# A change to a kernel

A Trainium2 kernel in raw Bass. Each change is traced through the code before it is run; then its result is given, and at the end why.

## The inputs

From the reference program:

~~~python
kernel_name = 'mk_cond_seq_d4_seqx_r8_6e42ae'
~~~

The reference program's inputs, by name, type and shape:

~~~text
x: float32 [32, 32, 256]
itok_B_1_2: int32 [32]
itok_B_17_1546: int32 [32]
_lenS: int32 [32]
L0_cond_W_down: float32 [3, 256, 128]
L0_cond_b_down: float32 [3, 128]
L0_cond_W_up: float32 [3, 128, 256]
L0_cond_b_up: float32 [3, 256]
L0_cond_gamma: float32 [3, 256]
L0_cond_beta: float32 [3, 256]
L1_cond_Wq: float32 [256, 256]
L1_cond_Wk: float32 [256, 256]
L1_cond_Wv: float32 [256, 256]
L1_cond_Wp: float32 [256, 256]
L1_cond_bp: float32 [256]
L1_cond_cW1: float32 [256, 1024]
L1_cond_cb1: float32 [1024]
L1_cond_cW2: float32 [1024, 256]
L1_cond_cb2: float32 [256]
L1_cond_mW1: float32 [512, 1024]
L1_cond_mb1: float32 [1024]
L1_cond_mW2: float32 [1024, 256]
L1_cond_mb2: float32 [256]
L2_cond_W_down: float32 [3, 256, 128]
L2_cond_b_down: float32 [3, 128]
L2_cond_W_up: float32 [3, 128, 256]
L2_cond_b_up: float32 [3, 256]
L2_cond_gamma: float32 [3, 256]
L2_cond_beta: float32 [3, 256]
L3_cond_W_down: float32 [3, 256, 128]
L3_cond_b_down: float32 [3, 128]
L3_cond_W_up: float32 [3, 128, 256]
L3_cond_b_up: float32 [3, 256]
L3_cond_ln_w: float32 [3, 256]
L3_cond_ln_b: float32 [3, 256]
~~~

## The kernel

This version passes the check below. Parts that the changes do not touch are left out, as marked.

~~~python
from contextlib import ExitStack
import concourse.bass as bass
from concourse import mybir
F32 = mybir.dt.float32
F32R = mybir.dt.float32r
I32 = mybir.dt.int32
U32 = mybir.dt.uint32
ALU = mybir.AluOpType
ACT = mybir.ActivationFunctionType
X_AXIS = mybir.AxisListType.X
P = 128
B, S, D = 32, 32, 256
N = B * S
R = 3
KD = D // P
HID = 4 * D
JT = HID // P
HALF = N // 2
G = HALF // P
WB = P // S
WIN = N // P
# ... lines 22 to 31 stand in the diff
BD, GAMMA0, BETA0, GAMMA2, BETA2 = (0, 1, 2), 3, 5, 7, 9
PER_ROLE = 11
BP = PER_ROLE * R
CB1, CB2 = BP + KD, BP + KD + JT
MB1, MB2 = CB2 + KD, CB2 + KD + JT
ROWS = MB2 + KD
# ... lines 38 to 45 stand in the diff
def row_column(c):
    return FULL + c - MESSY[0] if c in MESSY else full_column(c)
def role_columns(c):
# ... lines 49 to 51 left out
def place_of(layer, c):
    return ORDER[layer].index(c)
def like_done(layer, c):
    return 1 + sum((d in MESSY) == (c in MESSY) for d in ORDER[layer][:place_of(layer, c)])
def passes_of(layer):
    return [(c, column) for c in ORDER[layer] for column in role_columns(c)]
def pass_of(layer, c):
    return [n for n, (d, _) in enumerate(passes_of(layer)) if d == c]
# ... lines 60 to 64 left out
def plan():
    return [
        ("warm", 10), ("fold_transpose", 0), ("fold_transpose", 1), ("warm", 3), ("order",), ("fold_transpose", 2),
        ("pick_vecs",), ("spread",), ("fold", 0, 0), ("first_hot",), ("fold", 0, 1), ("sort_rest",), ("fold_low", 0),
        ("fold", 1, 0), ("chunk_vecs",), ("vectors",), ("load", 0, 0), ("fold", 1, 1), ("load", 0, 1),
        ("down", 0, 0), ("fold_low", 1), ("down", 0, 1), ("sort_codes",), ("up", 0, 0), ("up", 0, 1), ("load", 0, 2),
        ("load", 0, 3), ("center", 0, 0), ("rest",), ("center", 0, 1), ("down", 0, 2), ("load", 0, 6),
        ("load", 0, 7), ("up", 0, 2), ("turn", 0, 0), ("late_biases",), ("weights", 0, 0), ("seq_vecs",),
        ("center", 0, 2), ("down", 0, 3), ("down", 0, 6), ("load", 0, 4), ("up", 0, 3), ("turn", 0, 1),
        ("down", 0, 7), ("center", 0, 3), ("turn", 0, 2), ("up", 0, 6), ("up", 0, 7), ("turn", 0, 3),
        ("center", 0, 6), ("split", 0, 0), ("load", 0, 5), ("down", 0, 4), ("down", 0, 5), ("turn", 0, 6),
        ("token_tables",), ("center", 0, 7), ("project", 0, 0), ("weights", 0, 1), ("up", 0, 4), ("center", 0, 4),
        ("turn", 0, 7), ("split", 1, 0), ("project", 0, 1), ("up", 0, 5), ("turn", 0, 4), ("scores", 0), ("codes",),
        ("values", 0, 0), ("center", 0, 5), ("values", 0, 1), ("probs", 0), ("turn", 0, 5), ("split", 1, 1),
        ("mix", 0), ("project", 1, 0), ("weights", 1), ("weights", 2), ("project", 1, 1), ("values", 1, 0),
        ("scores", 1), ("values", 1, 1), ("hidden", 0, 0), ("hidden", 0, 1), ("probs", 1), ("hidden", 0, 2),
# ... lines 81 to 103 stand in the diff
    with ExitStack() as ctx:
        at = [(nc.sbuf_base + 31) // 32 * 32]
        def place(name, shape, dt, offset=None):
# ... lines 107 to 116 left out
        bank = [ctx.enter_context(nc.psum_tensor(f"bank{b}", [P, 512], F32)) for b in range(8)]
# ... lines 118 to 204 left out
        zB = [place(f"zB{i}", [P, KD, P], F32) for i in range(XSLOTS)]
        hB = [place(f"hB{i}", [P, 2, P], F32) for i in range(XSLOTS)]
        yB = [place(f"yB{i}", [P, D], F32) for i in range(YSLOTS)]
        statsA = place("statsA", [P, YSLOTS, 9], F32)
        mvA = place("mvA", [P, YSLOTS, 3], F32)
        statsB = place("statsB", [P, YSLOTS, 9], F32)
        mvB = place("mvB", [P, YSLOTS, 3], F32)
# ... lines 212 to 229 left out
        ao = [[place(f"ao{h}_{x}", [P, KD, HALF], F32R) for x in "hl"] for h in range(2)]
# ... lines 231 to 255 left out
        mw1 = [place(f"mw1_{x}", [P, 2 * KD, HID], F32R) for x in "hl"]
# ... lines 257 to 267 left out
        wdA_in = [sem(f"wdA_in{i}") for i in range(WSLOTS)]
        wuA_in = [sem(f"wuA_in{i}") for i in range(WSLOTS)]
        wdB_in = [sem(f"wdB_in{i}") for i in range(WSLOTS)]
        wuB_in = [sem(f"wuB_in{i}") for i in range(WSLOTS)]
        wd_last_in = {key: sem(f"wd_last_in{key[0]}_{key[1]}") for key in last_at}
        wu_last_in = {key: sem(f"wu_last_in{key[0]}_{key[1]}") for key in last_at}
# ... lines 274 to 279 left out
        out_done = [sem(f"out_done{i}") for i in range(YSLOTS)]
# ... lines 281 to 297 left out
        w_ready = sem("w_ready")
# ... lines 299 to 313 left out
        normB_ready = sem("normB_ready")
# ... lines 315 to 319 left out
        hB_ready = sem("hB_ready")
        hA_raw = sem("hA_raw")
        hB_raw = sem("hB_raw")
        hA_kept = sem("hA_kept")
        hB_kept = sem("hB_kept")
# ... lines 325 to 333 left out
        zB_rest = sem("zB_rest")
        downB_ps = sem("downB_ps")
        upB_ps = sem("upB_ps")
        varB_ready = sem("varB_ready")
        rstdB_ready = sem("rstdB_ready")
        out_ready = sem("out_ready")
        last_done = sem("last_done")
# ... lines 341 to 353 left out
        g_high = sem("g_high")
        g_ready = sem("g_ready")
        outer_ps = sem("outer_ps")
        cms_full_ready = sem("cms_full_ready")
        cms_high = sem("cms_high")
# ... lines 359 to 364 stand in the diff
            found = []
            for n in pass_of(layer, c):
                if (layer, n) in last_at:
                    found.append((wd_last[layer, n], wu_last[layer, n], wd_last_in[layer, n], wu_last_in[layer, n], 16))
                    continue
                kind, i = home(layer, n)
                down, up, down_in, up_in = (wdA, wuA, wdA_in, wuA_in) if kind == "A" else (wdB, wuB, wdB_in, wuB_in)
                s = i % WSLOTS
                found.append((down[s], up[s], down_in[s], up_in[s], 16 * (i // WSLOTS + 1)))
            return found
        def like_a(layer, c):
            return like_done(layer, c) + ((len(MESSY) if c in MESSY else FULL) if layer else 0)
        def chain_bank(layer, c):
# ... lines 378 to 385 stand in the diff
            return 2 + j % (3 if phase < 3 else 2)
        def x1_done(c):
            return (x1_rest, like_done(0, c)) if c in MESSY else (x1_window, KD * like_done(0, c))
# ... lines 389 to 395 stand in the diff
        def rows(w, t):
            return a[w][t * P:(t + 1) * P, :]
# ... lines 398 to 401 left out
        def tiled(slot):
            return stage[slot][:, :].rearrange("p (k n) -> p k n", n=D)
        def square(w):
            return tiled("qkvp".index(w) // 2)[:, KD * ("qkvp".index(w) % 2):KD * ("qkvp".index(w) % 2 + 1), :]
# ... lines 406 to 410 left out
        for t in range(2 * KD):
            pieces.append((rows("L1_cond_mW1", t), wide, [w[:, t, :] for w in mw1]))
# ... lines 413 to 415 left out
            return (p + 2) % STAGE, p // STAGE + 1
        def load_row(eng, c, j):
# ... lines 418 to 424 stand in the diff
        @block.sync
        def _(sp):
            sp.dma_start(roles_i[:, :], a["itok_B_1_2"].partition_broadcast(P)).then_inc(ids_in, 16)
            sp.dma_start(square("k"), a["L1_cond_Wk"].rearrange("(k p) n -> p k n", p=P)).then_inc(square_in["k"], 16)
            sp.dma_start(role_col_i[:, 1:2], a["itok_B_17_1546"].rearrange("(b o) -> b o", o=1)).then_inc(codes_in, 16)
            def piece(p):
                slot, _ = filling(p)
                src, view, _ = pieces[p]
                if p == 1:
                    sp.wait_ge(wT_ps, 2)
                elif p == 2:
                    sp.wait_ge(fold_ps, KD)
                elif p > 2:
                    sp.wait_ge(w_ready, p - STAGE + 1)
                sp.dma_start(view(slot), src).then_inc(stage_in[slot], 16)
            role = {}
            def load_roles(columns):
                _, values = nc.values_load_multi_w_load_instructions(
# ... lines 443 to 451 left out
            def adapter_weights(layer, n):
                c, column = passes_of(layer)[n]
                kind, i = home(layer, n)
                slot = i % WSLOTS
                down, up, down_in, up_in = (wdA, wuA, wdA_in, wuA_in) if kind == "A" else (wdB, wuB, wdB_in, wuB_in)
                if i >= WSLOTS:
                    user, m = USERS[kind][i - WSLOTS]
                    if user == 3:
                        sp.wait_ge(upB_ps, place_of(3, passes_of(3)[m][0]) + 1)
                    else:
                        sp.wait_ge(upA_ps, lane_a(user, passes_of(user)[m][0]) + 1)
                fetch(layer, role[column], down[slot], up[slot], down_in[slot], up_in[slot])
            sp.wait_ge(constants, 3)
            for m, w in enumerate(("L0_cond_b_up", "L2_cond_b_up", "L3_cond_b_up")):
                sp.dma_start(bu_rows[0:2 * R, m, :],
                             a[w].unsqueeze(0).to_broadcast([2, R, D])).then_inc(bu_late_in if m else bu_in, 16)
            sp.dma_start(square("p"), a["L1_cond_Wp"].rearrange("(k p) n -> p k n", p=P)).then_inc(square_in["p"], 16)
# ... lines 469 to 473 left out
            sp.wait_ge(chunks_ready, 1)
            load_roles(range(FULL))
            for n in range(PASSES):
                if passes_of(0)[n] == (MESSY[0], FULL):
                    sp.wait_ge(rest_roles_ready, 1)
                    load_roles(range(FULL, PASSES))
                adapter_weights(0, n)
                if n == PASSES - 1:
                    piece(1)
            for name, w in (("gamma3", "L3_cond_ln_w"), ("beta3", "L3_cond_ln_b")):
                sp.dma_start(table[name][:, :, :], a[w].partition_broadcast(P)).then_inc(tables_in, 16)
            piece(2)
            piece(3)
            for n in range(WSLOTS):
                adapter_weights(2, n)
                adapter_weights(3, n)
            for p in range(4, len(pieces)):
                piece(p)
            sp.wait_ge(w_ready, len(pieces))
# ... lines 493 to 505 stand in the diff
        @block.tensor
        def _(pe):
            read = [None] * 8
            def take(b, done, value):
                if read[b]:
                    pe.wait_ge(*read[b])
                read[b] = (done, value)
            def split_matmul(dst, w, x, first, last):
                pe.matmul(dst, w[0], x[0], start=first, stop=False)
                pe.matmul(dst, w[0], x[1], start=False, stop=False)
                return pe.matmul(dst, w[1], x[0], start=False, stop=last)
            def keep_warm(n):
                pe.wait_ge(warm_ready, 1)
                for _ in range(n):
# ... lines 520 to 575 left out
            def load(layer, c):
# ... lines 577 to 580 left out
                take(b, xA_ready, n + 1)
# ... lines 582 to 584 left out
                tr.then_inc(xT_ps, 1)
            def down(layer, c):
                b = chain_bank(layer, c)
# ... lines 588 to 603 stand in the diff
                    pe.matmul(bank[b][:, m * P:(m + 1) * P], x[:, m, :], ident[:, :], start=(m == 0), stop=False,
                              is_transpose=True, skip_group_check=True)
                pe.matmul(bank[b][:, 0:D], hot[:, c, :], bu[:, (0, 2, 3).index(layer), :], start=False, stop=True,
                          skip_group_check=True)
                for part, (wd, _, w_in, _, filled) in enumerate(weights_of(layer, c)):
                    pe.wait_ge(w_in, filled)
                    for k in range(KD):
                        mm = pe.matmul(bank[b][:, D + part * P:D + (part + 1) * P], wd[:, k, :], x[:, k, :],
                                       start=False, stop=(k == KD - 1), skip_group_check=True)
                mm.then_inc(done, 1)
            def up(layer, c):
# ... lines 615 to 621 stand in the diff
                    h, done = hA[i % XSLOTS], upA_ps
                turns = weights_of(layer, c)
                for part, (_, wu, _, w_in, filled) in enumerate(turns):
                    pe.wait_ge(w_in, filled)
                    mm = pe.matmul(dst, h[:, part, :], wu[:, :], start=False, stop=(part == len(turns) - 1),
                                   skip_group_check=True)
                mm.then_inc(done, 1)
            def turn(layer, c):
                b, i = turn_bank(layer, c), lane_a(layer, c)
                if layer == 0:
                    take(b, *x1_done(c))
# ... lines 633 to 655 left out
            def scores(h):
                pe.wait_ge(y_ready, KD * (h + 1))
                take(SCORE_BANKS[h], dots_copied, 2 * (h + 1))
                for n in range(G):
                    for k in range(KD):
                        mm = pe.matmul(bank[SCORE_BANKS[h]][:, n * P:(n + 1) * P], y_T[:, k, n * P:(n + 1) * P],
                                       x1T[:, k, h * HALF + n * P:h * HALF + (n + 1) * P],
                                       start=(k == 0), stop=(k == KD - 1))
                mm.then_inc(scores_ps, 1)
            def mix(h):
                pe.wait_ge(values_ready, 2 * (h + 1))
                pe.wait_ge(probs_ready, h + 1)
                for m in range(KD):
                    take(m, ao_ready, KD * h + m + 1)
                    for n in range(G):
# ... lines 671 to 680 stand in the diff
                    w, x = cw1, [(ao[h], k) for k in range(KD)]
                else:
                    pe.wait_ge(w_ready, 8)
# ... lines 684 to 689 stand in the diff
            def outer(phase, part):
                w = cw2 if phase < 2 else mw2
                final = phase - 2 + part // 4
                base = 2 * (part // 4)
                if part % 4 == 0:
                    for m in range(KD):
                        if phase < 2:
                            take(m, cms_full_ready, KD * phase + m + 1)
                        else:
                            take(base + m, x2_ready, KD * final + m + 1)
                    pe.wait_ge(w_ready, 4 if phase < 2 else 10)
                width = HALF if phase < 3 else HALF // 2
                lo = width * (part // 4)
                for q in range(JT // 2) if phase < 3 else (part % 4,):
                    tiles = (2 * q, 2 * q + 1)
                    pe.wait_ge(g_ready, phase * JT + tiles[-1] + 1)
                    for m in range(KD):
                        for k in tiles:
                            mm = split_matmul(bank[base + m][:, 0:width], [v[:, k, m * P:(m + 1) * P] for v in w],
                                              [v[:, k, lo:lo + width] for v in g], k == 0, k == JT - 1)
                        if k == JT - 1:
                            mm.then_inc(outer_ps, 1)
# ... lines 712 to 718 stand in the diff
        @block.scalar
        def _(act):
            act.dma_start(role_col_i[:, 0:1], a["itok_B_1_2"].rearrange("(b o) -> b o", o=1)).then_inc(ids_in, 16)
# ... lines 722 to 755 left out
            def load(layer, c):
# ... lines 757 to 760 left out
                if n >= XSLOTS:
                    act.wait_ge(downA_ps, n - XSLOTS + 1)
                act.copy(xA[n % XSLOTS][:, :, :].rearrange("p k n -> p (k n)"),
# ... lines 764 to 773 stand in the diff
                    if i >= XSLOTS:
                        act.wait_ge(upA_ps, i - XSLOTS + 1)
                    dst, done, raw = hA[i % XSLOTS], hA_ready, hA_raw
                kind = (0, 2, 3).index(layer)
                if c not in MESSY:
                    act.activation(dst[:, 0, :], bank[chain_bank(layer, c)][:, D:D + P], ACT.Gelu,
                                   bias=chunk_vecs[:, BD[kind], full_column(c):full_column(c) + 1]).then_inc(done, 1)
                    return
                for part in range(2):
                    n = (c - MESSY[0]) * WB + part * (WB - 1)
                    ins = act.activation(dst[:, part, :], bank[chain_bank(layer, c)][:, D + part * P:D + (part + 1) * P],
                                         ACT.Gelu, bias=seq_vecs[:, BD[kind], n:n + 1])
                ins.then_inc(raw, 1)
            def turn0(c):
# ... lines 788 to 790 left out
                for m in range(KD):
                    src = bank[turn_bank(0, c)][:, m * P:(m + 1) * P]
                    ins = act.activation(x1T[:, m, c * P:(c + 1) * P], src, ACT.Identity,
                                         bias=chunk_vecs[:, BETA0 + m, full_column(c):full_column(c) + 1],
                                         scale=chunk_vecs[:, GAMMA0 + m, full_column(c):full_column(c) + 1])
                    ins.then_inc(x1_window, 1)
            def turn2(c):
# ... lines 798 to 807 stand in the diff
                ins.then_inc(zB_ready, 1)
            def values(h, q):
# ... lines 810 to 817 left out
            def scores(h):
# ... lines 819 to 822 left out
                for q in range(2, WB):
                    lo, hi = S * q, S * (q + 1)
                    src = bank[SCORE_BANKS[h]][lo:hi, :].rearrange("p (g n) -> p g n", n=P)
                    ins = act.copy(dots[lo:hi, :, :], src[:, :, lo:hi])
                ins.then_inc(dots_copied, 1)
# ... lines 828 to 830 left out
            def mix(h):
                for m in range(KD):
                    act.wait_ge(mix_ps, KD * h + m + 1)
                    act.activation(ao[h][0][:, m, :], bank[m][:, :], ACT.Identity,
                                   bias=vecs[:, BP + m:BP + m + 1]).then_inc(ao_high, 1)
# ... lines 836 to 842 stand in the diff
                n, width = phase * JT + j, PHASES[phase][1]
                b = ring_bank(phase, j)
                if phase == 2 and j < 4:
                    if j == 0:
                        act.wait_ge(rows_in_ready, 1)
                    row[LAST[j // 2], 2 + j % 2] = load_row(act, LAST[j // 2], 2 + j % 2)
# ... lines 849 to 852 left out
                act.activation(g_full[n % 2][:, 0:width], bank[b][:, 0:width], ACT.Gelu, bias=bias)
                if phase and j == 0:
                    act.wait_ge(outer_ps, KD * phase)
                act.activation(g[0][:, j, 0:width], bank[b][:, 0:width], ACT.Gelu,
                               bias=bias).then_inc(g_high, 1)
            def outer(phase, part):
# ... lines 859 to 872 left out
        def _(dve):
            own = [0]
            def link(ins):
                own[0] += 1
                ins.then_inc(dve_own, 1)
                dve.wait_ge(dve_own, own[0])
            def then(ins):
                own[0] += 1
                ins.then_inc(dve_own, 1)
# ... lines 882 to 997 left out
            def sort_codes():
                dve.tensor_scalar(full_window[:, :], window_of[:, :], is_full[:, 0:1], None, ALU.mult)
                link(dve.tensor_scalar(full_seat[:, :], count_row[0:B, 0:WB], in_four[:, 0:1], None, ALU.is_equal))
                for lo, first, n in ((0, 0, 4), (24, 4, 2)):
                    ins = dve.tensor_tensor(sorts[:, lo:lo + WB * n].rearrange("p (w j) -> p w j", j=WB),
                                            full_window[:, first:first + n].unsqueeze(2).to_broadcast([B, n, WB]),
                                            full_seat[:, :].unsqueeze(1).to_broadcast([B, n, WB]), ALU.mult)
                ins.then_inc(code_sorts_ready, 1)
            def targets():
# ... lines 1007 to 1009 left out
                for m in range(KD):
                    ins = dve.tensor_scalar(target[:, m, :], codes[:, :], (part_col, part_col2)[m][:, 0:1],
                                            vecs[:, CB2 + m:CB2 + m + 1], ALU.is_equal, ALU.add)
                ins.then_inc(codes_ready, 1)
# ... lines 1014 to 1032 left out
            def weights(p, *part):
                slot, fill = filling(p)
                _, view, parts = pieces[p]
                if p == 4:
                    dve.wait_ge(mix_ps, 2 * KD)
                if p == 8:
                    dve.wait_ge(hidden_ps, 2 * JT)
# ... lines 1040 to 1044 left out
                ins = dve.tensor_tensor(low, src, high.bitcast(F32), ALU.subtract)
                if part != (0,):
                    ins.then_inc(w_ready, 1)
            def moments(y, st, mv, k, done):
                if k == 0:
                    dve.wait_ge(constants, 3)
                link(dve.bn_stats(st[:, k, 0:6], y))
                dve.bn_aggr(mv[:, k, 0:2], st[:, k, :]).then_inc(done, 1)
            role = {}
            def load(layer, c):
# ... lines 1055 to 1058 left out
                dve.wait_ge(downA_ps, i - XSLOTS + 1)
                dve.tensor_scalar(xA[i % XSLOTS][:, :, :], x1T[:, :, c * P:(c + 1) * P], 0.0, 1.0,
                                  ALU.max, ALU.min).then_inc(xA_ready, 1)
            def down(layer, c):
                if c not in MESSY:
# ... lines 1064 to 1070 stand in the diff
                h = h[:, :, :].rearrange("p k (j s) -> p (k j) s", s=S)
                dve.tensor_tensor(h, h, keep[:, c - MESSY[0], :, :].rearrange("p k j -> p (k j)").unsqueeze(2)
                                  .to_broadcast([P, 2 * WB, S]), ALU.mult).then_inc(done, 1)
            def turn(layer, c):
                if c not in MESSY:
                    return
                dve.wait_ge(normA_T_ps, lane_a(layer, c) + 1)
                if layer == 0:
                    if c == MESSY[0]:
# ... lines 1080 to 1087 stand in the diff
                link(dve.tensor_tensor(dst, bank[turn_bank(layer, c)][:, 0:D].rearrange("p (m j s) -> p m j s", m=KD, s=S),
                                       vec(n), ALU.mult))
# ... lines 1090 to 1097 stand in the diff
                    y = bank[chain_bank(layer, c)][:, 0:D]
                    dve.wait_ge(upA_ps, i + 1)
                    moments(y, statsA, mvA, k, varA_ready)
            def center(layer, c):
                i = lane_a(layer, c)
                k = i % YSLOTS
                dve.wait_ge(rstdA_ready, i + 1)
                if i >= YSLOTS:
                    dve.wait_ge(normA_T_ps, i - YSLOTS + 1)
                dve.tensor_scalar(yA[k][:, :], bank[chain_bank(layer, c)][:, 0:D], mvA[:, k, 0:1], mvA[:, k, 2:3],
                                  ALU.subtract, ALU.mult).then_inc(normA_ready, 1)
            def tables_of(c):
                if c in MESSY:
                    return [token_table[name][c - MESSY[0]][:, :] for name in ("gamma3", "beta3")]
# ... lines 1112 to 1131 stand in the diff
                if h == 0:
                    dve.wait_ge(x1_window, KD * HALF_FULL)
                    cols = slice(0, HALF)
                elif part == 0:
                    dve.wait_ge(x1_window, KD * FULL)
                    cols = slice(HALF // 2, HALF)
                else:
                    dve.wait_ge(x1_rest, len(MESSY))
                    cols = slice(0, HALF // 2)
                src = x1T[:, :, h * HALF + cols.start:h * HALF + cols.stop]
                high, low = (v[:, :, cols] for v in x1[h])
                link(dve.tensor_copy(high, src))
                dve.tensor_tensor(low, src, high.bitcast(F32), ALU.subtract).then_inc(x1_split, 1)
            def scores(h):
                dve.wait_ge(scores_ps, h + 1)
                for q in range(2):
                    lo, hi = S * q, S * (q + 1)
                    src = bank[SCORE_BANKS[h]][lo:hi, :].rearrange("p (g n) -> p g n", n=P)
                    ins = dve.tensor_copy(dots[lo:hi, :, :], src[:, :, lo:hi])
                ins.then_inc(dots_copied, 1)
# ... lines 1152 to 1155 left out
            def soften(h):
# ... lines 1157 to 1165 left out
                for q in range(WB):
                    lo, hi = S * q, S * (q + 1)
                    ins = dve.transpose(probs_T[lo:hi, :, lo:hi], probs[lo:hi, :, :])
                ins.then_inc(probs_ready, 1)
# ... lines 1170 to 1175 left out
            def hidden(phase, j):
                n, width = phase * JT + j, PHASES[phase][1]
                dve.wait_ge(g_high, n + 1)
# ... lines 1179 to 1182 left out
            def outer(phase, part):
# ... lines 1184 to 1199 left out
                else:
                    final = phase - 2 + part // 4
                    lo, width = FINALS[final]
                    dve.wait_ge(sum_ready, KD * (lo // HALF + 1))
# ... lines 1204 to 1220 left out
        def _(pool):
            own = [0]
            def link(ins):
                own[0] += 1
                ins.then_inc(pool_own, 1)
# ... lines 1226 to 1237 left out
            iota(row_col[:, :], [[0, 1]], 0, S).then_inc(constants, 1)
# ... lines 1239 to 1250 left out
            def gather(c):
                n, column = place_of(0, c), row_column(c)
                pool.indirect_dma_start(
                    out=x_tok[n][:, :], out_offset=None, in_=a["x"].rearrange("b s d -> (b s) d"),
                    in_offset=bass.IndirectOffsetOnAxis(ap=from_row_i[:, column:column + 1], axis=0)
# ... lines 1256 to 1260 left out
            def rest():
                pool.wait_ge(rest_rows_ready, 1)
                for c in (d for d in range(WIN) if d not in EARLY):
                    gather(c)
                pool.memset(probs_T[:, :, :], 0.0).then_inc(constants, 1)
            def token_tables():
                pool.wait_ge(token_roles_ready, 1)
                for name, w in (("gamma3", "L3_cond_ln_w"), ("beta3", "L3_cond_ln_b")):
                    for m in range(len(MESSY)):
                        pool.indirect_dma_start(
                            out=token_table[name][m][:, :], out_offset=None, in_=a[w],
                            in_offset=bass.IndirectOffsetOnAxis(ap=token_role_i[:, m:m + 1], axis=0)
                            ).then_inc(token_tables_in, 16)
            def rstd(mv, k, ready, n, done):
                pool.wait_ge(ready, n)
# ... lines 1276 to 1282 stand in the diff
            def finish(layer, c):
# ... lines 1284 to 1295 stand in the diff
                        pool.wait_ge(cms_full_ready, KD * phase + m + 1)
                        half = x1T[:, m, phase * HALF:(phase + 1) * HALF]
                        pool.tensor_tensor(half, half, cms_full[:, m, :], ALU.add).then_inc(sum_ready, 1)
            do = {"order": find_order, "rest": rest, "token_tables": token_tables, "up": up, "finish": finish, "outer": outer}
            for name, *args in steps:
# ... lines 1301 to 1307 stand in the diff
    from concourse.bass_utils import run_bass_kernel_spmd
    nc = bacc.Bacc("TRN2", target_bir_lowering=False, num_devices=1)
    arrays, aps = {}, {}
    for name, value in inputs.items():
        if name == "_lenS":
            continue
# ... lines 1314 to 1316 left out
    out = nc.dram_tensor("out", (B, S, D), F32, kind="ExternalOutput").ap()
    build(nc, aps, out)
    return run_bass_kernel_spmd(nc, [arrays], core_ids=[0]).results[0]["out"]
~~~

## The check

Each version is built for the chip and then run in the instruction-level simulator with its race detector on. The run must end, and the outputs must be finite and agree with the reference within bounds. A version can fail by a data race, a semaphore race, a deadlock, NaN or inf, wrong values, a read of memory that it has not written, or a refusal by the build. The simulator fills memory that was never written with NaN and refuses most reads of bytes that still belong to an earlier tile. The race detector takes semaphore waits and drains, with what follows from them, as order. Queue order serves between TensorE's matmuls and transposes, except in the row-tile case below; on another engine it does not order a compute instruction's write after an earlier compute instruction's read, whatever the distance. It also counts as data races, when nothing orders them, two engines on one PSUM bank and 32-partition quadrant, reads included; two matmuls from different row tiles of one tiling mode into one bank and quadrant; and two Pool instructions in which different Q7 cores both read or both write the same 16 partitions, the cores being counted from each operand's start partition. A wait on an engine's compute instruction covers its earlier compute instructions. Most reads of SBUF or PSUM bytes last written under another tensor's name are refused, padding included.

## Change 1, to the kernel above

~~~diff
--- before.py
+++ after.py
@@ -22,10 +22,12 @@
 MESSY = (4, 5)
 FULL = WIN - len(MESSY)
 PASSES = FULL + 2 * len(MESSY)
-ORDER = {0: (0, 1, 2, 3, 6, 7, 4, 5), 2: tuple(range(WIN)), 3: tuple(range(WIN))}
+LATE = (4, 5, 6, 7, 0, 1, 2, 3)
+ORDER = {0: (0, 1, 2, 3, 6, 7, 4, 5), 2: LATE, 3: LATE}
 HALF_FULL = 4
 EARLY = (0, 1, 2, 3, 6, 7)
-LAST = (WIN - 2, WIN - 1)
+LAST = LATE[-2:]
+FULL_FIRST = 6
 SLOTTED = PASSES - len(LAST)
 LN_EPS = 1e-5
 SCALE = float(D) ** -0.5
@@ -38,8 +40,8 @@
 XSLOTS, YSLOTS, WSLOTS, TSLOTS = 3, 4, 4, 8
 LOAD_BANKS = (2, 2, 1, 2, 1, 2, 1, 2)
 PROJECT_BANKS, SCORE_BANKS = (0, 4), (0, 7)
-PHASES = ((0, HALF), (HALF, HALF), (0, HALF), (HALF, HALF))
-FINALS = ((0, HALF), (HALF, HALF // 2), (HALF + HALF // 2, HALF // 2))
+PHASES = ((0, HALF), (HALF, HALF), (HALF, HALF), (0, HALF))
+FINALS = ((HALF, HALF), (0, HALF // 2), (HALF // 2, HALF // 2))
 STAGE = 3
 def full_column(c):
     return c if c < MESSY[0] else c - len(MESSY)
@@ -81,23 +83,24 @@
         ("hidden", 0, 3), ("weights", 3), ("hidden", 0, 4), ("hidden", 0, 5), ("mix", 1), ("hidden", 0, 6),
         ("hidden", 0, 7), ("weights", 4), ("outer", 0, 0), ("weights", 5), ("hidden", 1, 0), ("hidden", 1, 1),
         ("weights", 6), ("hidden", 1, 2), ("hidden", 1, 3), ("hidden", 1, 4), ("weights", 7), ("hidden", 1, 5),
-        ("hidden", 1, 6), ("hidden", 1, 7), ("outer", 1, 0), ("weights", 8), ("hidden", 2, 0), ("hidden", 2, 1),
-        ("hidden", 2, 2), ("hidden", 2, 3), ("weights", 9), ("hidden", 2, 4), ("hidden", 2, 5), ("hidden", 2, 6),
-        ("hidden", 2, 7), ("outer", 2, 0), ("load", 2, 0), ("load", 2, 1), ("hidden", 3, 0), ("down", 2, 0),
-        ("hidden", 3, 1), ("load", 2, 2), ("up", 2, 0), ("down", 2, 1), ("hidden", 3, 2), ("load", 2, 3),
-        ("center", 2, 0), ("hidden", 3, 3), ("up", 2, 1), ("turn", 2, 0), ("center", 2, 1), ("hidden", 3, 4),
-        ("down", 3, 0), ("down", 2, 2), ("turn", 2, 1), ("hidden", 3, 5), ("down", 2, 3), ("down", 3, 1),
-        ("outer", 3, 0), ("hidden", 3, 6), ("up", 2, 2), ("center", 2, 2), ("up", 2, 3), ("hidden", 3, 7),
-        ("outer", 3, 1), ("up", 3, 0), ("close", 3, 0), ("turn", 2, 2), ("outer", 3, 2), ("up", 3, 1),
-        ("outer", 3, 3), ("down", 3, 2), ("center", 2, 3), ("outer", 3, 4), ("load", 2, 4), ("close", 3, 1),
-        ("down", 2, 4), ("finish", 3, 0), ("load", 2, 5), ("up", 3, 2), ("outer", 3, 5), ("up", 2, 4),
-        ("finish", 3, 1), ("turn", 2, 3), ("center", 2, 4), ("close", 3, 2), ("finish", 3, 2), ("outer", 3, 6),
-        ("down", 2, 5), ("outer", 3, 7), ("down", 3, 3), ("load", 2, 6), ("load", 2, 7), ("turn", 2, 4),
-        ("up", 2, 5), ("up", 3, 3), ("center", 2, 5), ("down", 2, 6), ("down", 2, 7), ("close", 3, 3), ("up", 2, 6),
-        ("turn", 2, 5), ("up", 2, 7), ("finish", 3, 3), ("down", 3, 4), ("center", 2, 6), ("center", 2, 7),
-        ("down", 3, 5), ("up", 3, 4), ("close", 3, 4), ("finish", 3, 4), ("turn", 2, 6), ("turn", 2, 7),
-        ("up", 3, 5), ("down", 3, 6), ("close", 3, 5), ("up", 3, 6), ("close", 3, 6), ("down", 3, 7),
-        ("finish", 3, 5), ("finish", 3, 6), ("up", 3, 7), ("close", 3, 7), ("finish", 3, 7),
+        ("hidden", 1, 6), ("hidden", 1, 7), ("outer", 1, 0), ("weights", 8), ("hidden_ahead", 2, 0),
+        ("hidden_ahead", 2, 1), ("hidden_ahead", 2, 2), ("hidden", 2, 0), ("hidden", 2, 1), ("hidden", 2, 2),
+        ("hidden", 2, 3), ("weights", 9), ("hidden", 2, 4), ("hidden", 2, 5), ("hidden", 2, 6), ("hidden", 2, 7),
+        ("outer", 2, 0), ("load", 2, 4), ("load", 2, 5), ("hidden", 3, 0), ("down", 2, 4), ("hidden", 3, 1),
+        ("load", 2, 6), ("up", 2, 4), ("down", 2, 5), ("hidden", 3, 2), ("load", 2, 7), ("center", 2, 4),
+        ("hidden", 3, 3), ("up", 2, 5), ("turn", 2, 4), ("center", 2, 5), ("hidden", 3, 4), ("down", 3, 4),
+        ("down", 2, 6), ("turn", 2, 5), ("hidden", 3, 5), ("down", 2, 7), ("down", 3, 5), ("outer", 3, 0),
+        ("hidden", 3, 6), ("up", 2, 6), ("center", 2, 6), ("up", 2, 7), ("hidden", 3, 7), ("outer", 3, 1),
+        ("up", 3, 4), ("close", 3, 4), ("turn", 2, 6), ("outer", 3, 2), ("up", 3, 5), ("outer", 3, 3),
+        ("down", 3, 6), ("center", 2, 7), ("outer", 3, 4), ("load", 2, 0), ("close", 3, 5), ("down", 2, 0),
+        ("finish", 3, 4), ("load", 2, 1), ("up", 3, 6), ("outer", 3, 5), ("up", 2, 0), ("finish", 3, 5),
+        ("turn", 2, 7), ("center", 2, 0), ("close", 3, 6), ("finish", 3, 6), ("outer", 3, 6), ("down", 2, 1),
+        ("outer", 3, 7), ("down", 3, 7), ("load", 2, 2), ("load", 2, 3), ("turn", 2, 0), ("up", 2, 1), ("up", 3, 7),
+        ("center", 2, 1), ("down", 2, 2), ("down", 2, 3), ("close", 3, 7), ("up", 2, 2), ("turn", 2, 1),
+        ("up", 2, 3), ("finish", 3, 7), ("down", 3, 0), ("center", 2, 2), ("center", 2, 3), ("down", 3, 1),
+        ("up", 3, 0), ("close", 3, 0), ("finish", 3, 0), ("turn", 2, 2), ("turn", 2, 3), ("up", 3, 1),
+        ("down", 3, 2), ("close", 3, 1), ("up", 3, 2), ("close", 3, 2), ("down", 3, 3), ("finish", 3, 1),
+        ("finish", 3, 2), ("up", 3, 3), ("close", 3, 3), ("finish", 3, 3),
     ]
 def build(nc, a, out):
     steps = plan()
@@ -359,6 +362,8 @@
         cms_ready = sem("cms_ready")
         sum_ready = sem("sum_ready")
         x2_ready = sem("x2_ready")
+        def turn_of(c):
+            return LATE.index(c)
         def lane_a(layer, c):
             return place_of(layer, c) + (WIN if layer else 0)
         def weights_of(layer, c):
@@ -378,8 +383,8 @@
             if layer == 0:
                 return 4 + place_of(0, c) % 3
             if layer == 2:
-                return (2 if c in LAST else 4) + c % 2
-            return (0 if c in LAST else 6) + c % 2
+                return (2 if c in LAST else 4) + turn_of(c) % 2
+            return (0 if c in LAST else 6) + turn_of(c) % 2
         def turn_bank(layer, c):
             return (6 if place_of(0, c) == WIN - 1 else 7) if layer == 0 else chain_bank(2, c)
         def ring_bank(phase, j):
@@ -389,7 +394,7 @@
         def zB_done(c):
             return (zB_rest, like_done(2, c)) if c in MESSY else (zB_ready, like_done(2, c))
         def first_final(c):
-            return sum((c + 1) * P > tok for tok, _ in FINALS)
+            return 1 + [lo <= c * P < lo + width for lo, width in FINALS].index(True)
         def half_of(phase):
             lo, width = PHASES[phase]
             return lo // HALF, slice(lo % HALF, lo % HALF + width)
@@ -418,7 +423,7 @@
             return eng.value_load(from_row_i[S * j:S * j + 1, row_column(c):row_column(c) + 1], min_val=0, max_val=N - S)
         def store(eng, c, j, row):
             eng.dma_start(out.rearrange("b s d -> (b s) d")[bass.ds(row, S), :],
-                          yB[c % YSLOTS][S * j:S * (j + 1), :]).then_inc(last_done, 16)
+                          yB[turn_of(c) % YSLOTS][S * j:S * (j + 1), :]).then_inc(last_done, 16)
         down_w = {0: "L0_cond_W_down", 2: "L2_cond_W_down", 3: "L3_cond_W_down"}
         up_w = {0: "L0_cond_W_up", 2: "L2_cond_W_up", 3: "L3_cond_W_up"}
         block = ctx.enter_context(nc.Block())
@@ -493,13 +498,14 @@
             for layer, n in last_at:
                 fetch(layer, role[passes_of(layer)[n][1]], wd_last[layer, n], wu_last[layer, n],
                       wd_last_in[layer, n], wu_last_in[layer, n])
-            for n in range(WSLOTS, SLOTTED):
-                adapter_weights(2, n)
-                adapter_weights(3, n)
+            for n in range(WSLOTS, SLOTTED, 2):
+                for layer in (2, 3):
+                    adapter_weights(layer, n)
+                    adapter_weights(layer, n + 1)
             sp.wait_ge(rows_in_ready, 1)
             row = {(c, j): load_row(sp, c, j) for c in LAST for j in range(0, 2)}
             for c in LAST:
-                sp.wait_ge(out_ready, c + 1)
+                sp.wait_ge(out_ready, turn_of(c) + 1)
                 for j in range(0, 2):
                     store(sp, c, j, row[c, j])
             sp.wait_ge(last_done, 16 * WB * len(LAST))
@@ -588,16 +594,16 @@
                 if layer == 0:
                     take(b, normA_ready, place_of(0, c) + 1)
                 if layer == 3:
-                    take(b, normB_ready, c + 1)
+                    take(b, normB_ready, turn_of(c) + 1)
                     pe.wait_ge(*zB_done(c))
-                    x, done = zB[c % XSLOTS], downB_ps
+                    x, done = zB[turn_of(c) % XSLOTS], downB_ps
                 else:
                     i = lane_a(layer, c)
                     if layer == 2:
                         take(b, *zB_done(c))
                     pe.wait_ge(xA_ready, i + 1)
                     x, done = xA[i % XSLOTS], downA_ps
-                if c == 0:
+                if c == ORDER[layer][0]:
                     pe.wait_ge(bu_late_ready if layer else bu_ready, 1)
                 pe.wait_ge(hot_ready, 1 if c < MESSY[0] else 2)
                 for m in range(KD):
@@ -615,7 +621,7 @@
                 dst = bank[chain_bank(layer, c)][:, 0:D]
                 if layer == 3:
                     pe.wait_ge(hB_kept if c in MESSY else hB_ready, like_done(3, c))
-                    h, done = hB[c % XSLOTS], upB_ps
+                    h, done = hB[turn_of(c) % XSLOTS], upB_ps
                 else:
                     i = lane_a(layer, c)
                     pe.wait_ge(hA_kept if c in MESSY else hA_ready, like_a(layer, c))
@@ -671,10 +677,19 @@
                         mm = pe.matmul(bank[m][:, n * P:(n + 1) * P], values_tok[h][:, n, m * P:(m + 1) * P],
                                        probs_T[:, n, :], start=True, stop=True)
                     mm.then_inc(mix_ps, 1)
+            def hidden_ahead(phase, j):
+                (h, cols), b = half_of(phase), ring_bank(phase, j)
+                take(b, g_high, phase * JT + j + 1)
+                pe.wait_ge(w_ready, 8)
+                for k in range(KD):
+                    split_matmul(bank[b][:, 0:PHASES[phase][1]], [u[:, k, j * P:(j + 1) * P] for u in mw1],
+                                 [u[:, k, cols] for u in ao[h]], k == 0, False)
             def hidden(phase, j):
                 (h, cols), n = half_of(phase), phase * JT + j
                 b = ring_bank(phase, j)
-                take(b, g_high, n + 1)
+                ahead = ("hidden_ahead", phase, j) in steps
+                if not ahead:
+                    take(b, g_high, n + 1)
                 if phase < 2:
                     pe.wait_ge(w_ready, KD)
                     pe.wait_ge(ao_ready, KD * (h + 1))
@@ -684,6 +699,8 @@
                     pe.wait_ge(cms_ready, KD * (h + 1))
                     w, x = mw1, [(ao[h], k) for k in range(KD)] + [(cms[h], k) for k in range(KD)]
                 for k, (v, kk) in enumerate(x):
+                    if ahead and k < KD:
+                        continue
                     mm = split_matmul(bank[b][:, 0:PHASES[phase][1]], [u[:, k, j * P:(j + 1) * P] for u in w],
                                       [u[:, kk, cols] for u in v], k == 0, k == len(x) - 1)
                 mm.then_inc(hidden_ps, 1)
@@ -712,7 +729,7 @@
             do = {"warm": keep_warm, "vectors": vectors, "order": find_order, "rest": rest, "chunk_vecs": chunk_vectors, "seq_vecs": seq_vectors,
                   "codes": codes_sorted, "fold_transpose": fold_transpose, "fold": fold,
                   "load": load, "down": down, "up": up, "turn": turn, "values": values, "project": project, "scores": scores, "mix": mix,
-                  "hidden": hidden, "outer": outer}
+                  "hidden_ahead": hidden_ahead, "hidden": hidden, "outer": outer}
             for name, *args in steps:
                 if name in do:
                     do[name](*args)
@@ -764,10 +781,11 @@
                          bank[LOAD_BANKS[n]][:, 0:D]).then_inc(xA_ready, 1)
             def down(layer, c):
                 if layer == 3:
-                    act.wait_ge(downB_ps, c + 1)
-                    if c >= XSLOTS:
-                        act.wait_ge(upB_ps, c - XSLOTS + 1)
-                    dst, done, raw = hB[c % XSLOTS], hB_ready, hB_raw
+                    n = turn_of(c)
+                    act.wait_ge(downB_ps, n + 1)
+                    if n >= XSLOTS:
+                        act.wait_ge(upB_ps, n - XSLOTS + 1)
+                    dst, done, raw = hB[n % XSLOTS], hB_ready, hB_raw
                 else:
                     i = lane_a(layer, c)
                     act.wait_ge(downA_ps, i + 1)
@@ -798,10 +816,11 @@
                 if c in MESSY:
                     return
                 act.wait_ge(normA_T_ps, lane_a(2, c) + 1)
-                if c >= XSLOTS:
-                    act.wait_ge(downB_ps, c - XSLOTS + 1)
+                n = turn_of(c)
+                if n >= XSLOTS:
+                    act.wait_ge(downB_ps, n - XSLOTS + 1)
                 for m in range(KD):
-                    ins = act.activation(zB[c % XSLOTS][:, m, :], bank[turn_bank(2, c)][:, m * P:(m + 1) * P],
+                    ins = act.activation(zB[n % XSLOTS][:, m, :], bank[turn_bank(2, c)][:, m * P:(m + 1) * P],
                                          ACT.Identity,
                                          bias=chunk_vecs[:, BETA2 + m, full_column(c):full_column(c) + 1],
                                          scale=chunk_vecs[:, GAMMA2 + m, full_column(c):full_column(c) + 1])
@@ -836,7 +855,7 @@
             row = {}
             def finish(layer, c):
                 if c in LAST:
-                    act.wait_ge(out_ready, c + 1)
+                    act.wait_ge(out_ready, turn_of(c) + 1)
                     for j in range(2, WB):
                         store(act, c, j, row[c, j])
             def hidden(phase, j):
@@ -1064,7 +1083,7 @@
                     return
                 if layer == 3:
                     dve.wait_ge(hB_raw, like_done(3, c))
-                    h, done = hB[c % XSLOTS], hB_kept
+                    h, done = hB[turn_of(c) % XSLOTS], hB_kept
                 else:
                     dve.wait_ge(hA_raw, like_a(layer, c))
                     h, done = hA[lane_a(layer, c) % XSLOTS], hA_kept
@@ -1080,8 +1099,7 @@
                         dve.wait_ge(seq_vecs_ready, 1)
                     dst, done, n = x1T[:, :, c * P:(c + 1) * P], x1_rest, GAMMA0
                 else:
-                    dve.wait_ge(downB_ps, c - XSLOTS + 1)
-                    dst, done, n = zB[c % XSLOTS][:, :, :], zB_rest, GAMMA2
+                    dst, done, n = zB[turn_of(c) % XSLOTS][:, :, :], zB_rest, GAMMA2
                 dst = dst.rearrange("p m (j s) -> p m j s", s=S)
                 vec = lambda v: (seq_vecs[:, v:v + KD, (c - MESSY[0]) * WB:(c - MESSY[0] + 1) * WB].unsqueeze(3)
                                  .to_broadcast([P, KD, WB, S]))
@@ -1090,8 +1108,8 @@
                 dve.tensor_tensor(dst, dst, vec(n + KD), ALU.add).then_inc(done, 1)
             def up(layer, c):
                 if layer == 3:
-                    dve.wait_ge(upB_ps, c + 1)
-                    moments(bank[chain_bank(3, c)][:, 0:D], statsB, mvB, c % YSLOTS, varB_ready)
+                    dve.wait_ge(upB_ps, turn_of(c) + 1)
+                    moments(bank[chain_bank(3, c)][:, 0:D], statsB, mvB, turn_of(c) % YSLOTS, varB_ready)
                 else:
                     i = lane_a(layer, c)
                     k = i % YSLOTS
@@ -1112,20 +1130,22 @@
                 r = role[full_column(c)]
                 return [table[name][:, bass.ds(r, 1), :].rearrange("p r n -> p (r n)") for name in ("gamma3", "beta3")]
             def close(layer, c):
-                k = c % YSLOTS
-                if c == 0:
+                n = turn_of(c)
+                k = n % YSLOTS
+                if c == FULL_FIRST:
                     dve.wait_ge(tables_in, 2 * 16)
                 if c == MESSY[0]:
                     dve.wait_ge(token_tables_in, 2 * len(MESSY) * 16)
-                if c >= YSLOTS:
-                    dve.wait_ge(out_done[k], 16 * (c // YSLOTS))
-                dve.wait_ge(varB_ready, c + 1)
+                if n >= YSLOTS:
+                    dve.wait_ge(out_done[k], 16 * (n // YSLOTS))
+                dve.wait_ge(varB_ready, n + 1)
                 dve.scalar_tensor_tensor(out=yB[k][:, :], in0=bank[chain_bank(3, c)][:, 0:D], scalar=mvB[:, k, 0:1],
                                          in1=tables_of(c)[0], op0=ALU.subtract, op1=ALU.mult).then_inc(normB_ready, 1)
             def finish(layer, c):
-                k = c % YSLOTS
-                dve.wait_ge(rstdB_ready, c + 1)
-                dve.wait_ge(normB_ready, c + 1)
+                n = turn_of(c)
+                k = n % YSLOTS
+                dve.wait_ge(rstdB_ready, n + 1)
+                dve.wait_ge(normB_ready, n + 1)
                 dve.scalar_tensor_tensor(out=yB[k][:, :], in0=yB[k][:, :], scalar=mvB[:, k, 2:3],
                                          in1=tables_of(c)[1], op0=ALU.mult, op1=ALU.add).then_inc(out_ready, 1)
             def split(h, part):
@@ -1276,7 +1296,7 @@
                 pool.tensor_tensor(mv[:, k, 2:3], mv[:, k, 1:2], power[:, :], ALU.pow).then_inc(done, 1)
             def up(layer, c):
                 if layer == 3:
-                    rstd(mvB, c % YSLOTS, varB_ready, c + 1, rstdB_ready)
+                    rstd(mvB, turn_of(c) % YSLOTS, varB_ready, turn_of(c) + 1, rstdB_ready)
                 else:
                     i = lane_a(layer, c)
                     rstd(mvA, i % YSLOTS, varA_ready, i + 1, rstdA_ready)
@@ -1284,12 +1304,12 @@
                 if c in LAST:
                     return
                 column = row_column(c)
-                pool.wait_ge(out_ready, c + 1)
+                pool.wait_ge(out_ready, turn_of(c) + 1)
                 pool.indirect_dma_start(
                     out=out.rearrange("b s d -> (b s) d"),
                     out_offset=bass.IndirectOffsetOnAxis(ap=from_row_i[:, column:column + 1], axis=0),
-                    in_=yB[c % YSLOTS][:, :], in_offset=None,
-                    bounds_check=N - 1, oob_is_err=False).then_inc(out_done[c % YSLOTS], 16)
+                    in_=yB[turn_of(c) % YSLOTS][:, :], in_offset=None,
+                    bounds_check=N - 1, oob_is_err=False).then_inc(out_done[turn_of(c) % YSLOTS], 16)
             def outer(phase, part):
                 if phase < 2:
                     for m in range(KD):
@@ -1301,7 +1321,7 @@
                 if name in do:
                     do[name](*args)
             for k in range(YSLOTS):
-                pool.wait_ge(out_done[k], 16 * sum(c not in LAST for c in range(k, WIN, YSLOTS)))
+                pool.wait_ge(out_done[k], 16 * sum(c not in LAST for c in LATE[k::YSLOTS]))
 def kernel(**inputs):
     import numpy as np
     import concourse.bacc as bacc
~~~

### Trace

1. The diff, hunk by hunk.
   - Constants: `LATE = (4,5,6,7,0,1,2,3)` orders layers 2 and 3; `LAST` becomes (2,3); `FULL_FIRST = 6`. `PHASES[2]`, `PHASES[3]` swap halves, and `FINALS` is reordered.
   - `plan()`: late steps are renamed c to (c+4)%8, and three `hidden_ahead` steps are added.
   - `turn_of(c)` replaces c in the banks and in the slots of zB, hB, yB, statsB and mvB; also in the counts on `downB_ps`, `upB_ps`, `varB_ready`, `rstdB_ready`, `normB_ready`, `out_ready` and `out_done`.
   - `first_final` is rewritten; sync's late weight loop goes in pairs.
   - PE: `hidden_ahead` is added, `hidden` skips k < KD when ahead, and the `bu` wait follows ORDER.
   - DVE `turn` loses `dve.wait_ge(downB_ps, c - XSLOTS + 1)`; the `close` table waits move.

2. Passes. `role_columns` is unseen, but PASSES = 6+4 = 10 implies two passes per messy chunk. Layers 2 and 3 now run 4,4,5,5,6,7,0,1,2,3, so passes 0–3 are messy and 8, 9 are chunks 2, 3. SLOTTED = 8, and LAST covers the final two, which are single-pass. `last_at` is unseen, but `for layer, n in last_at` with n = 8, 9 fits if it is built from LAST or SLOTTED.

3. Weight slots. WSLOTS = 4: passes 0..3 fill slots 0..3 with chunks 4 and 5. Pass 4 (chunk 6) reuses slot 0 after the up of chunk 4. Kind "A" also holds layer 0's ten passes, so `home` and `USERS` decide there, unseen. The `USERS` wait is keyed through `passes_of(user)[m][0]`, so it follows ORDER.

4. Sync order. Loop n = 4, 6: (2,4),(2,5),(3,4),(3,5),(2,6),(2,7),(3,6),(3,7). If `home` keeps B for layer 3, (3,4) waits for `upB_ps` ≥ place(4)+1 = 1, i.e. up(3,4). (3,5) reuses slot 1, also chunk 4. (3,6) and (3,7) reuse slots 2 and 3, chunk 5: `upB_ps` ≥ 2. For kind A, (2,4) would need up(2,4), (2,6) up(2,5). Can PE need a weight before sync may pass? PE order: up(2,4), down(2,5), up(2,5), down(3,4), down(2,6) [pass 4: after up(2,4), already done], down(2,7) [pass 5: chunk 4, done], down(3,5), up(2,6), up(2,7), up(3,4), up(3,5), down(3,6) [pass 4 of layer 3: after up(3,4), earlier], down(2,0) [pass 6 of layer 2: after (3,4),(3,5) in sync's queue, which wait for up(3,4), earlier than down(2,0)]. down(2,1) is pass 7 and is queued before (3,6). down(3,7) is pass 5, done. No cycle under this mapping. The pair order matters: in the old order (2,5) would sit behind (3,4), hence behind up(3,4), while down(2,7) precedes up(3,4).

5. Layer-3 last weights: chunk 2 and 3 fetches come right after `w_ready`, into dedicated buffers. If those overlay earlier buffers, the wait on `w_ready` ≥ len(pieces) is unchanged, but the overlay is unseen. `w_ready` 10 belongs to weights 9, issued inside phase 2; a buffer overlaid on mw1 could not be meant, as mw1 is used until phase 3, and the dependence is not altered here.

6. Which x1T half does layer 2 read? Phase 2 is now HALF..N, so chunks 4–7 come first. `FINALS[0] = (HALF, HALF)`, final 0. `first_final(4..7)` = 1+0 = 1; chunks 0,1: tokens 0, 128 in (0,256) give 2; chunks 2,3: 256, 384 give 3. `x2_ready` counts KD per final: first_final values 1, 2, 3 fit the uses. load(2,0) comes after outer(3,4)? PE outer(3,3) ends the first quarter and (3,0..3) is part//4 = 0: final = 3-2+0 = 1, which is (0,256). load(2,2) follows outer(3,7). Order holds.

7. DVE outer: `lo, width = FINALS[final]`, `dve.wait_ge(sum_ready, KD*(lo//HALF+1))`: final 0, lo = 512, wants 4, both phases; Pool increments `sum_ready` KD per phase in phases 0 and 1 from `cms_full_ready`. Final 1 wants 2, already met. Addressing x1T by lo follows FINALS. PE's `lo = width*(part//4)` indexes g within the phase: part 4 covers columns 256..511 of the half, matching FINALS[2] = (256,256).

8. `half_of(2)` = (1, 0..512), `half_of(3)` = (0, …). Hidden phase 2 waits `cms_ready` ≥ KD*2 for h = 1, produced in phase 1's outer, which precedes. DVE outer for phase 1 must run before PE hidden 2; it follows from PE outer(1,0) needing no later PE step.

9. `hidden_ahead(2,j)`, j = 0..2: bank `ring_bank(2,j)` = 2 + j%3 = 2,3,4 (phase < 3; an unseen line precedes this return but phase 0/1 use the same form). `take(b, g_high, 16+j+1)`: `take` first waits the previous registered reader, then records `g_high` 17+j. The previous holders are phase-1 hidden at the same bank, j = 5,6,7 → 4,2,3 with g_high values 14,15,16. Are they read by ACT only? The g_full activation precedes the g_high one on ACT, so the count covers both. Bank 4 could be a ring bank in phase 1 only if outer phase 1 uses banks 0,1 (base 0): yes, `bank[base + m]`, m 0..1. No overlap.

10. Group split. In ahead, k = 0 starts with start=True; k = 1 ends stop=False. In `hidden`, k = 0,1 are skipped; k = 2,3 use start = (k==0) False, last at k = 3. Each bank carries one group of [P,512] and nothing else touches banks 2, 3, 4 in between: outer(1,0) is before, hidden(2,3) takes bank 2 after hidden(2,0). Accumulation continues on set bits.

11. ahead's operands: ao[1] k 0,1 requires `ao_ready` ≥ 4. hidden(1,·) waited `ao_ready` KD*2 = 4 earlier on PE. mw1 rows k = 0,1 are pieces 4..7, `w_ready` 8: pieces are numbered 0..; cw1 is w_ready KD = 2, cw2 4, mw1 four pieces to 8, mw2 10. Good. weights(8) waits `hidden_ps` ≥ 16, all phase-1 hidden, independent of ahead. hidden(2,j) waits g for `take` only when not ahead, and j = 3 takes bank 2 after g_high 17. ACT's g_high 17 waits for hidden_ps 17 presumably, incremented by hidden(2,0) before: fine.

12. Does overwriting ao[h] threaten? cms writes go to cms. No change.

13. hidden phase 3 banks: 2 + j%2. Layer-2 chain banks: LATE 4..: 4 + turn%2; layer 3: 6 + turn%2; LAST: 2+turn%2 and 0+turn%2. Renamed positions equal old numbers (turn = old c), so bank timelines match the prior plan.

14. zB slots: turn 0..7 %3. DVE turn for messy c in layer 2 (turns 0, 1): previously c = 4, 5 required downB_ps 2, 3. Now turn < XSLOTS, zB slots 0, 1 are first used, so no earlier reader exists. ACT turn2 for turns 2.. : n ≥ 3 wait `downB_ps` n-2. Turn 3 (chunk 7) reuses slot 0 after down(3,4). Closed. hB: messy at turns 0,1, ACT's waits use n. DVE's in-place keep on hB follows hB_raw. For hB at n = 3 (slot 0) `upB_ps` ≥ 1 covers it.

15. Counters split by kind. hB_ready: like_done(3, c) counts similar chunks in ORDER: chunk 6 →1, 7→2, 0→3. zB_rest for 4 → 1, 5 → 2. `like_a(2,c)` adds 2 or 6. All rest on ORDER.

16. PE down: `bu_late_ready` is waited at c == ORDER[layer][0] = 4. Hot: `hot_ready, 1 if c < MESSY[0] else 2` by chunk; c = 4 gives 2, satisfied since layer 0.

17. `take(b, normB_ready, turn+1)` after `take` for LAST: banks of turns. The entry for layer 2 `take(b, *zB_done(c))`: for c = 4, zB_rest 1. DVE turn reads the bank, `link`s, then incs on the add; it covers the read.

18. close: FULL_FIRST 6 waits tables; MESSY[0] = 4 at turn 0 waits token tables for both. `tables_of` for a full chunk uses `role[full_column(c)]`, with dve role loads unseen, keyed possibly at some step in the load/split region; full_column unaffected. Is yB free of an overlay on ao or others? Unseen. Does chunk 4 at turn 0 need anything more? token_table gathered in phase 0.

19. yB reuse: turn 4 (chunk 0), k = 0, waits out_done[0] ≥ 16 from finish(3,4) on Pool; turns 5 for k=1, 6,7 for k 2,3, all 16. Pool order: finish(3,4) precedes. Pool messy scatter uses `row_column(4)` = FULL+0 = 6; EARLY/rest rows tables exist. Messy chunk 4 store previously used the same path. Final Pool wait: LATE[k::4] = (4,0),(5,1),(6,2),(7,3): 32,32,16,16. Matches.

20. LAST = (2,3): stores by contiguous S rows through `load_row(from_row_i[S*j, row_column(c)])`. Full chunks have whole 32-row sequences in order, as 6 and 7 did; the old LAST was full too. `row_column(2)` = 2. ACT loads `row[LAST[j//2], 2+j%2]` for j 0..3 after rows_in_ready: whether from_row_i columns 2, 3 are covered by that semaphore is for unseen lines; EARLY contains them, and they are sorted no later than 6, 7. `last_done` 16*4*2.

21. DVE/ACT layer-2 load: DVE `load` clamps for i: `downA_ps, i-XSLOTS+1` with i = place+8. DVE order for load(2,4) after outer(2,0), own-engine order on x1T: the wait lines are left out; x2_ready via first_final is presumably used there, value KD*1. DVE reads what it wrote with a count matched.

22. Weighing: every count maps through turn_of or ORDER; the removed wait guards a slot now on first use; weight prefetch order shows no cycle. The riskiest new access is `hidden_ahead` writing banks 2–4, closed by `take(b, g_high, …)` on phase 1's readers. Residual doubt sits in unseen `home`/`USERS` and role loading. The forecast is a pass.

Verdict before the run: it passes the check (chance of passing: 77 in 100).

### Result

The version passed the check.

## Why change 1 passed

A near version deadlocked:

~~~text
DeadlockException: Deadlock detected!
simulate(): machine quiescent with 21 timeline(s) still parked — deadlock:
  Core 0: PE waits for SP, SP waits for PE.
  Core 0: PE is stuck at I-1446 (Matmult, kernel.py:616): wdA_in3 (Sem115) is 32 and must be >= 48. SP I-400 (DMAC
~~~

From that version to this one:

~~~diff
--- before.py
+++ after.py
@@ -499,7 +499,8 @@
                 fetch(layer, role[passes_of(layer)[n][1]], wd_last[layer, n], wu_last[layer, n],
                       wd_last_in[layer, n], wu_last_in[layer, n])
-            for n in range(WSLOTS, SLOTTED):
-                adapter_weights(2, n)
-                adapter_weights(3, n)
+            for n in range(WSLOTS, SLOTTED, 2):
+                for layer in (2, 3):
+                    adapter_weights(layer, n)
+                    adapter_weights(layer, n + 1)
             sp.wait_ge(rows_in_ready, 1)
             row = {(c, j): load_row(sp, c, j) for c in LAST for j in range(0, 2)}
~~~

The riskiest place is the order in which sync prefetches the slotted weights. Program order on that queue comes from the code: a parked `sp.wait_ge` in `adapter_weights` holds everything behind it. Taking the unprinted `home` and `USERS` to keep layer 3 on kind B in pass order, sync waits before layer 3's pass 4 on `upB_ps` for the user four passes earlier, chunk 4, so for `("up", 3, 4)`. PE issues `("down", 2, 7)`, layer 2's pass 5, before `("up", 3, 4)`.

The near version's loop calls `adapter_weights(2, n)` then `adapter_weights(3, n)`, which puts layer 3's pass 4 ahead of layer 2's pass 5. PE then waits for a weight that sits behind a wait on PE.

The message fits. `wdA_in3` at 32 needing 48 is the third fill of slot 3, hence index i = 11. The parked matmul is likely that of `("down", 2, 7)`, and SP's I-400 likely layer 3's pass 4 fetch; `home` is not printed.

The passing loop steps by 2 and issues `adapter_weights(layer, n)` and `adapter_weights(layer, n + 1)` for layer 2 first. By the same reading, passes 4 and 5 of layer 2 wait only for `("up", 2, 4)`, which PE issues earlier.

On a chip. No chip run of this version is shown, and a pass in the simulator leaves that open.

The trace in hindsight. The forecast was right. Step 4 decided it: it followed PE's order and named the old order's cycle, "(2,5) would sit behind (3,4), hence behind up(3,4), while down(2,7) precedes up(3,4)", which the near run bears out.

Step 3 is likely false for kind A: "Pass 4 (chunk 6) reuses slot 0". The message's slot 3 at 48 means i = 11; if that is pass 5, pass 4 has i = 10, slot 2. The reuse distance of four passes is unaffected. On the same reading its "Kind "A" also holds layer 0's ten passes" is false too: pass 5 at i = 11 leaves six places before layer 2, and ten would have asked for 64.

Two small slips changed nothing. Step 9 says that "an unseen line precedes this return", but the diff's `def ring_bank(phase, j):` is line 385 and the printed return follows it directly. Step 11 gives mw1's rows k = 0,1 as pieces 4..7, but those four pieces are k = 0 to 3, one piece for each `t`.

Steps 3, 4, 5, 18, 20 and 21 leaned partly on left-out lines (`home`, `USERS`, overlays, row loads). The pass settles those doubts for the checker.

To carry over. When a change reorders the consumers of slotted weights, list the single prefetch queue's fetches with the release each one waits for, and check that no fetch stands behind a wait for a PE step that comes after the step needing that fetch.
